# A change to a kernel

A Trainium2 kernel in raw Bass. Each change is traced through the code before it is run; then its result is given, and at the end why.

## The inputs

From the reference program:

~~~python
kernel_name = 'mk_conv_attn_hybrid_d2_conv_nhwc256_r4_432037'
~~~

The reference program's inputs, by name, type and shape:

~~~text
x: float32 [4, 16, 16, 64]
L0_conv_offset_w: float32 [3, 3, 64, 27]
L0_conv_offset_b: float32 [1, 1, 1, 27]
L0_conv_dcn_weight: float32 [64, 64, 3, 3]
L1_attn_w_qkv: float32 [768, 64]
L1_attn_w_out: float32 [64, 256]
L1_attn_b_out: float32 [64]
L1_attn_w1: float32 [256, 64]
L1_attn_wv: float32 [256, 64]
L1_attn_w2: float32 [64, 256]
L1_attn_ln1_g: float32 [64]
L1_attn_ln1_b: float32 [64]
L1_attn_ln2_g: float32 [64]
L1_attn_ln2_b: float32 [64]
L1_ffn_U_i: float32 [64, 64]
L1_ffn_V_i: float32 [64, 64]
L1_ffn_b_i: float32 [64]
L1_ffn_U_f: float32 [64, 64]
L1_ffn_V_f: float32 [64, 64]
L1_ffn_b_f: float32 [64]
L1_ffn_U_c: float32 [64, 64]
L1_ffn_V_c: float32 [64, 64]
L1_ffn_b_c: float32 [64]
L1_ffn_U_o: float32 [64, 64]
L1_ffn_V_o: float32 [64, 64]
L1_ffn_b_o: float32 [64]
~~~

## The kernel

This version passes the check below. Parts that the changes do not touch are left out, as marked.

~~~python
from contextlib import ExitStack
import numpy as np
import concourse.bass as bass
from concourse import mybir
F32 = mybir.dt.float32
BF16 = mybir.dt.bfloat16
ALU = mybir.AluOpType
ACT = mybir.ActivationFunctionType
AX = mybir.AxisListType
P = 128
B, SIDE, C = 4, 16, 64
N = SIDE * SIDE
TAPS = 9
OFFS = 3 * TAPS
OFFS2 = 2 * OFFS
ZC = TAPS * C // 2
HALVES = N // P
HEADS, HD = 8, 32
HG = HEADS * HD // P
HPG = HEADS // HG
DFF = 256
FT = DFF // P
TT = 32
NT = N // TT
STEPS = TT
HC = C // 2
CHUNK = 16
HATS_AT = 3
FIRST = QUERIES = -5
BLOCKS = -4
EXP_TABLE = 0
HEADS_0 = 13
HEADS_1 = 20
PROJECT = 21
PROJECTED = GELU_TABLE = 22
WIDEN, GELU, GATED = 23, 24, 25
NARROW, NARROWED = 26, 27
NORM_1, NORM_2 = 24, 29
TOKENS = 30
AGGR = (23, 28, 31)
CELL_INPUT = 32
CELL_READY = 33
LEAD = 34
OUT_LAG = 2
GN_EPS = LN_EPS = 1e-5
COLS_LOAD = 4608
COLS_GROUPS = 4096
COLS_LN = 5632
COLS_TURN = 256
COLS_TURNED = 2048
COLS_EARLY = 1000
COLS_STEP = 2000
COLS_TABLE = 1500
K_ID, K_PAIR = 0, P
K_BASE = K_PAIR + P
K_GRID = K_BASE + HALVES * TAPS * 2
K_END = K_GRID + SIDE
CW_OW, CW_OB = 0, TAPS * OFFS2
CW_END = CW_OB + 1
AW_QKV, AW_OUT, AW_W1, AW_WV = 0, 768, 768 + HG * C, 768 + HG * C + DFF
AW_W2 = AW_WV + DFF
AW_BO = AW_W2 + FT * C
AW_END = AW_BO + 1
LW_V, LW_U, LW_END = 0, 3 * C, 6 * C
VEC_BO, VEC_G1, VEC_B1, VEC_G2, VEC_B2 = range(5)
def hybrid_kernel(nc, x_fm2, x_fm, conv_w, dcn_w, attn_w, lstm_w, vecs, consts, out):
    ctx = ExitStack()
    with ctx:
        def sb(name, shape, dt=F32):
            return ctx.enter_context(nc.sbuf_tensor(name, shape, dt))
        def bank(name):
            return ctx.enter_context(nc.psum_tensor(name, [P, 512], F32))
        def sem(name):
            return ctx.enter_context(nc.semaphore(name))
        X2 = sb("X2", [P, 2, N])
        X = sb("X", [C, B, N])
        CW = sb("CW", [P, CW_END])
        DW = sb("DW", [P, 2, TAPS * C])
        AW = sb("AW", [P, AW_END])
        LW = sb("LW", [C + 1, LW_END])
        VEC = sb("VEC", [P, 5, C])
        K = sb("K", [P, K_END])
# ... lines 83 to 86 left out
        OW = CW[:, CW_OW:CW_OB].rearrange("p (t o) -> p t o", t=TAPS)
        OB = CW[0:OFFS2, CW_OB:CW_OB + 1]
# ... lines 89 to 94 left out
        XN = sb("XN", [P, 2, SIDE + 2, SIDE + 2])
        XC = sb("XC", [P, 2, N])
        OM = sb("OM", [OFFS2, 2, N])
        POS = sb("POS", [P, 2, B, TAPS, HALVES])
        MK = sb("MK", [P, B, TAPS, HALVES])
        HAT = sb("HAT", [P, 2, B, TAPS, HALVES, SIDE])
        A = sb("A", [P, 4, HALVES, N])
        AT = sb("AT", [P, 4, 2, HALVES, P])
        Z = sb("Z", [P, 2, B, TAPS, C])
# ... lines 104 to 108 left out
        Y = sb("Y", [P, NT, C])
        YB = sb("YB", [P, NT, C])
        TB = sb("TB", [P, NT, C])
        YF = sb("YF", [P, B, N])
        KF = sb("KF", [P, HG, B, N])
        V = sb("V", [P, B, HALVES, HEADS * HD])
        QB = sb("QB", [P, HG, B, HPG, TT])
        nmax = sb("nmax", [P, 2])
        rsum = sb("rsum", [P, 2])
        rinv = sb("rinv", [P, 2])
        E = sb("E", [P, 2, N])
        ET = sb("ET", [P, 2, HALVES, P])
        O = sb("O", [P, HG, B, TT])
        AY = sb("AY", [P, P])
        R1 = sb("R1", [P, C])
        R2 = sb("R2", [P, C])
        X1 = sb("X1", [P, C])
        GE = sb("GE", [P, FT, P])
        FF = sb("FF", [P, FT, P])
        st = sb("st", [P, 3, 6])
        mv = sb("mv", [P, 3, 2])
        rs = sb("rs", [P, 3, 1])
        half_neg = sb("half_neg", [P, NT])
        T1 = sb("T1", [P, NT, C])
        LN3 = sb("LN3", [P, C])
        XT = sb("XT", [C + 1, NT, B, TT])
        VW = sb("VW", [P, 3, C])
        UW = sb("UW", [C + 1, 3, C])
        H = sb("H", [P, STEPS, B])
        HF = sb("HF", [C, B, TT])
        SA = sb("SA", [C, 2, B, 3])
        TO = sb("TO", [C, B])
        OUT = sb("OUT", [P, 2, C])
        scrap = sb("scrap", [1, 1])
        FB = sb("FB", [P, 512], BF16)
        banks = [bank(f"bank{i}") for i in range(8)]
        b_misc, b_om, b_omt = banks[0], banks[1], banks[2]
        b_z = banks[3:8] + banks[0:1]
        b_at = banks[1:4]
        b_cv = banks[4:6]
        b_t0 = (banks[0], banks[6])
        b_ig, b_o, b_fill, b_s0, b_s1, b_et, b_pv, b_t = banks
        b_s = [b_s0, b_s1]
        b_v = [b_t, b_ig, b_o, b_pv]
        b_w = [b_pv, b_t]
        CS = b_o[C:P, 0:3 * B].rearrange("p (b q) -> p b q", q=3)
        TC = b_o[C:P, 3 * B:4 * B]
        ld_x, ld_x1, ld_cw, ld_dw, ld_aw, ld_lw, ld_k, ld_v, zeroed, fb_zero, cs_zero = (sem(n) for n in (
            "ld_x", "ld_x1", "ld_cw", "ld_dw", "ld_aw", "ld_lw", "ld_k", "ld_v", "zeroed", "fb_zero", "cs_zero"))
        v_link = sem("v_link")
        p_link = sem("p_link")
        gn_sent, gn_avg, gn_var, gn_rs, xn_done, xc_done = (sem(n) for n in (
            "gn_sent", "gn_avg", "gn_var", "gn_rs", "xn_done", "xc_done"))
        om_mm, om_low, om_sb, omt_done, mask_act, dist, hat_abs, hat_act = (sem(n) for n in (
            "om_mm", "om_low", "om_sb", "omt_done", "mask_act", "dist", "hat_abs", "hat_act"))
        z_mm, z_sb, a_done, at_mm, at_sb, cv_mm, t0f_done = (sem(n) for n in (
            "z_mm", "z_sb", "a_done", "at_mm", "at_sb", "cv_mm", "t0f_done"))
        t0_mm, t0_sb, ln0_st, ln0_mv, ln0_rs, y_done, yt_mm, yf_done = (sem(n) for n in (
            "t0_mm", "t0_sb", "ln0_st", "ln0_mv", "ln0_rs", "y_done", "yt_mm", "yf_done"))
        k_mm, k_sb, v_mm, v_sb, yb_done = (sem(n) for n in ("k_mm", "k_sb", "v_mm", "v_sb", "yb_done"))
        q_mm, q_done, s_mm, s_max, e_done, e_inv, e_norm, et_mm, et_sb, pv_mm, o_done, o_act = (sem(n) for n in (
            "q_mm", "q_done", "s_mm", "s_max", "e_done", "e_inv", "e_norm", "et_mm", "et_sb", "pv_mm", "o_done", "o_act"))
        yf_mm = sem("yf_mm")
        y_mm, r_done, ay_done, h_mm, ge_done, ff_done, ff_mm, t_mv, t_rs, t1_done, ln3_done, xt_mm, xt_done = (
            sem(n) for n in ("y_mm", "r_done", "ay_done", "h_mm", "ge_done", "ff_done", "ff_mm", "t_mv",
                             "t_rs", "t1_done", "ln3_done", "xt_mm", "xt_done"))
        t_link = sem("t_link")
        st_done = sem("st_done")
        tp_link = sem("tp_link")
        lw_done, ig_mm, o_mm, gates, o_gate, u_done, cell, tanh_c, h_done = (sem(n) for n in (
            "lw_done", "ig_mm", "o_mm", "gates", "o_gate", "u_done", "cell", "tanh_c", "h_done"))
        hf_done, out_mm, out_add, stored = (sem(n) for n in ("hf_done", "out_mm", "out_add", "stored"))
        block = ctx.enter_context(nc.Block())
        GROUPS = [(b, k) for b in range(B) for k in range(TAPS)]
        UNITS = [(hg, b) for hg in range(HG) for b in range(B)]
        NU = len(UNITS)
        VHEADS = 6
        LAST = NT * STEPS
        def start(m):
            return m * STEPS - LEAD
        def at(g):
            return [(m, g - start(m)) for m in range(NT) if FIRST <= g - start(m) < LEAD]
        def leaving(g):
            m, o = divmod(g - OUT_LAG, STEPS)
            return m - 1 if o == 0 and 1 <= m <= NT else None
        VALUES_AT = (QUERIES, QUERIES + 1, 0, 1)
        VALUES_OUT_AT = (QUERIES, QUERIES + 1, 2, 3)
        EVERY = range(start(0) + FIRST, LAST + OUT_LAG + 2)
        @block.sync
        def _(sp):
            sp.dma_start(X2[:], x_fm2).then_inc(ld_x, 16)
            sp.dma_start(CW[:], conv_w).then_inc(ld_cw, 16)
            sp.dma_start(DW[:], dcn_w).then_inc(ld_dw, 16)
            sp.dma_start(AW[:], attn_w).then_inc(ld_aw, 16)
            sp.dma_start(VEC[:], vecs.rearrange("(o v) c -> o v c", o=1).to_broadcast([P, 5, C])).then_inc(ld_v, 16)
            for m in range(NT):
                sp.wait_ge(out_add, m + 1)
                if m >= 1:
                    sp.wait_ge(stored, 16 * m)
                sp.dma_start(out[m], OUT[:, m % 2, :]).then_inc(stored, 16)
            sp.wait_ge(stored, NT * 16)
        @block.gpsimd
        def _(pool):
            def link(ins, n=[0]):
                n[0] += 1
                ins.then_inc(p_link, 1)
                pool.wait_ge(p_link, n[0])
            nc.gpsimd.memset(XN[:], 0.0).then_inc(zeroed, 1)
            nc.gpsimd.memset(half_neg[:], -0.5).then_inc(zeroed, 1)
            nc.gpsimd.memset(H[:], 0.0).then_inc(zeroed, 1)
            nc.gpsimd.memset(VW[:], 0.0).then_inc(zeroed, 1)
            nc.gpsimd.memset(XT[:], 1.0).then_inc(zeroed, 1)
            nc.gpsimd.memset(SA[:], 1.0).then_inc(zeroed, 1)
            nc.gpsimd.memset(YF[:], 0.0).then_inc(zeroed, 1)
            nc.gpsimd.memset(AY[:], 0.0).then_inc(zeroed, 1)
            nc.gpsimd.memset(QB[:], 0.0).then_inc(zeroed, 1)
            pool.wait_ge(zeroed, 9)
            nc.gpsimd.memset(SA[:, 0, :, 0], 0.0).then_inc(zeroed, 1)
            pool.wait_ge(gn_var, 1)
            link(nc.gpsimd.tensor_scalar(gvar[:], gvar[:], GN_EPS, None, ALU.add))
            nc.gpsimd.tensor_tensor(grs[:, :, 0], gvar[:, :, 0], half_neg[:, 0:2], ALU.pow).then_inc(gn_rs, 1)
            pool.wait_ge(ld_lw, 16)
            for g, s in ((0, 0.5), (1, 1.0), (2, 0.5)):
                nc.gpsimd.tensor_scalar(VW[0:C, g, :], LW[0:C, LW_V + C * g:LW_V + C * (g + 1)], 0.5 * s, None,
                                        ALU.mult).then_inc(lw_done, 1)
                nc.gpsimd.tensor_scalar(UW[:, g, :], LW[:, LW_U + C * g:LW_U + C * (g + 1)], s, None,
                                        ALU.mult).then_inc(lw_done, 1)
            for i in range(2):
                half = slice(4 * i, 4 * i + 4)
                pool.wait_ge(ln0_mv, 4 * (i + 1))
                link(nc.gpsimd.tensor_scalar(rs0[:, half, 0], mv0[:, half, 1], LN_EPS, None, ALU.add))
                nc.gpsimd.tensor_tensor(rs0[:, half, 0], rs0[:, half, 0], half_neg[:, half], ALU.pow).then_inc(ln0_rs, 1)
            pool.wait_ge(ld_v, 16)
            pool.wait_ge(t0_sb, 2)
            nc.gpsimd.tensor_tensor(TB[:], T0[:], VEC[:, VEC_B2:VEC_B2 + 1, :].to_broadcast([P, NT, C]),
                                    ALU.add).then_inc(yb_done, 1)
            pool.wait_ge(y_done, NT)
            nc.gpsimd.tensor_tensor(YB[:], Y[:], VEC[:, VEC_BO:VEC_BO + 1, :].to_broadcast([P, NT, C]),
                                    ALU.add).then_inc(yb_done, 1)
            for g in EVERY:
                for m, o in at(g):
                    if o in AGGR:
                        j = AGGR.index(o)
                        i = 3 * m + j + 1
                        pool.wait_ge(t_mv, i)
                        nc.gpsimd.tensor_scalar(rs[:, j, :], mv[:, j, 1:2], LN_EPS, None, ALU.add).then_inc(tp_link, 1)
                        pool.wait_ge(tp_link, i)
                        nc.gpsimd.tensor_tensor(rs[:, j, :], rs[:, j, :], half_neg[:, 0:1], ALU.pow).then_inc(t_rs, 1)
                if g > 0 and g % STEPS == 0 and g < LAST:
                    m = g // STEPS - 1
                    if m >= 1:
                        pool.wait_ge(out_mm, m)
                    pool.wait_ge(h_done, g)
                    nc.gpsimd.tensor_copy(HF[:, :, 0:STEPS - 1], H[0:C, 1:STEPS, :].rearrange("p s b -> p b s")
                                          ).then_inc(hf_done, 1)
                    nc.gpsimd.tensor_copy(HF[:, :, STEPS - 1], H[0:C, 0, :]).then_inc(hf_done, 1)
        @block.tensor
        def _(pe):
            def fill(cols, idle):
                while cols >= 128:
                    n = min(cols, 512)
                    nc.tensor.matmul(idle[:, 0:n], FB[:, 0:P], FB[:, 0:n], start=True, stop=True)
                    cols -= n
# ... lines 272 to 286 left out
            def z(i):
                b, pt = divmod(i, 2)
                if i >= 3:
                    pe.wait_ge(z_sb, 2 * (i - 2))
                for m in range(2):
                    nc.tensor.matmul(b_z[2 * (i % 3) + m][:, 0:ZC],
                                     XC[:, b // 2, P * pt:P * (pt + 1)], DW[:, b % 2, ZC * m:ZC * (m + 1)],
                                     start=True, stop=True).then_inc(z_mm, 1)
# ... lines 295 to 306 left out
            def turn(g):
                pe.wait_ge(a_done, g + 1)
                if g == 0:
                    pe.wait_ge(dist, 1)
                if g >= 3:
                    pe.wait_ge(at_sb, g - 2)
                for pt in range(2):
                    for h in range(HALVES):
                        q = 2 * pt + h
                        mm = nc.tensor.transpose(b_at[g % 3][:, P * q:P * (q + 1)],
                                                 A[:, g % 4, h, P * pt:P * (pt + 1)], ident)
                mm.then_inc(at_mm, 1)
            def gather(g):
                b, k = GROUPS[g]
                pe.wait_ge(at_sb, g + 1)
                if g == 0:
                    pe.wait_ge(z_sb, 4 * B)
                if k == 0 and b >= 2:
                    pe.wait_ge(t0f_done, 2 * (b - 1))
                for pt in range(2):
                    mm = nc.tensor.matmul(b_cv[b % 2][C * pt:C * (pt + 1), 0:N], Z[:, pt, b, k, :],
                                          AT[:, g % 4, pt, :, :], start=(k == 0), stop=(k == TAPS - 1))
                mm.then_inc(cv_mm, 1)
            for g in range(len(GROUPS) + 1):
                if g < len(GROUPS):
                    turn(g)
                if g >= 1:
                    gather(g - 1)
            pe.wait_ge(t0f_done, 2 * B)
            for n in range(NT):
                mm = nc.tensor.transpose(b_t0[n // 4][:, C * (n % 4):C * (n % 4 + 1)],
                                         T0F[:, n, :, :].rearrange("p b t -> p (b t)"), ident[0:C, 0:C])
                if n % 4 == 3:
                    mm.then_inc(t0_mm, 1)
            fill(COLS_LN, banks[7])
            for i in range(2):
                for n in range(4 * i, 4 * i + 4):
                    pe.wait_ge(y_done, n + 1)
                    mm = nc.tensor.transpose(banks[1 + i][0:C, P * (n % 4):P * (n % 4 + 1)], Y[:, n, :], ident)
                    fill(COLS_TURN, banks[7])
                mm.then_inc(yt_mm, 1)
            fill(COLS_TURNED, banks[7])
            pe.wait_ge(ld_aw, 16)
            pe.wait_ge(zeroed, 10)
            pe.wait_ge(yf_done, 2)
            for i in range(4):
                hg, m = divmod(i, 2)
                nc.tensor.matmul(banks[3 + i][:], AW[:, AW_QKV + 256 + P * hg:AW_QKV + 256 + P * (hg + 1)],
                                 YF[:, 2 * m:2 * m + 2, :], start=True, stop=True).then_inc(k_mm, 1)
            def values(b):
                if b == 3:
                    pe.wait_ge(k_sb, 4)
                for h in range(HALVES):
                    mm = nc.tensor.matmul(b_v[b][:, 256 * h:256 * (h + 1)], YF[:, b, P * h:P * (h + 1)],
                                          AW[:, AW_QKV + 512:AW_QKV + 768], start=True, stop=True)
                mm.then_inc(v_mm, 1)
            def queries(m):
                if m >= 1:
                    pe.wait_ge(et_sb, NU * m)
                else:
                    pe.wait_ge(k_sb, 3)
                for hg in range(HG):
                    mm = nc.tensor.matmul(b_et[:, P * hg:P * (hg + 1)], AW[:, AW_QKV + P * hg:AW_QKV + P * (hg + 1)],
                                          YF[:, :, TT * m:TT * (m + 1)], start=True, stop=True)
                mm.then_inc(q_mm, 1)
                return 4 * HG * P
            def scores(m, u):
                hg, b = UNITS[u]
                i = NU * m + u
                if b == 0:
                    pe.wait_ge(q_done, NU * m + HPG * (hg + 1))
                if i >= 2:
                    pe.wait_ge(e_done, i - 1)
                else:
                    pe.wait_ge(k_sb, 4)
                nc.tensor.matmul(b_s[i % 2][:, 0:N], QB[:, hg, b, :, :].rearrange("p h t -> p (h t)"), KF[:, hg, b, :],
                                 start=True, stop=True).then_inc(s_mm, 1)
                return 4 * N
            def turn_probs(m, u):
                i = NU * m + u
                if u == 0:
                    pe.wait_ge(q_done, NU * (m + 1))
                elif i >= 1:
                    pe.wait_ge(et_sb, i)
                pe.wait_ge(e_norm, i + 1)
                for h in range(HALVES):
                    mm = nc.tensor.transpose(b_et[:, P * h:P * (h + 1)], E[:, i % 2, P * h:P * (h + 1)], ident)
                mm.then_inc(et_mm, 1)
                return 4 * P
# ... lines 396 to 413 left out
            def project(m):
                pe.wait_ge(o_done, VHEADS * (m + 1))
                pe.wait_ge(o_act, (HEADS - VHEADS) * (m + 1))
                for hg in range(HG):
                    mm = nc.tensor.matmul(b_t[0:C, 0:P], AW[:, AW_OUT + C * hg:AW_OUT + C * (hg + 1)],
                                          O[:, hg, :, :], start=(hg == 0), stop=(hg == HG - 1))
                mm.then_inc(yf_mm, 1)
                for hg in range(HG):
                    mm = nc.tensor.matmul(b_pv[:, 0:C], O[:, hg, :, :].rearrange("p b t -> p (b t)"),
                                          AW[:, AW_OUT + C * hg:AW_OUT + C * (hg + 1)], start=(hg == 0), stop=(hg == HG - 1))
                mm.then_inc(y_mm, 1)
                return 4 * HG * 2 * P
            def widen(m):
                pe.wait_ge(ay_done, m + 1)
                for half, dst in enumerate((b_t, b_pv)):
                    if half == 1:
                        pe.wait_ge(r_done, 2 * m + 1)
                    for j in range(FT):
                        w = AW_W1 + P * (FT * half + j)
                        mm = nc.tensor.matmul(dst[:, P * j:P * (j + 1)], AW[:, w:w + P], AY[:], start=True, stop=True)
                    mm.then_inc(h_mm, 1)
                return 4 * 2 * FT * P
            def narrow(m):
                for j in range(FT):
                    pe.wait_ge(ff_done, FT * m + j + 1)
                    if j == 0:
                        pe.wait_ge(ge_done, m + 1)
                    mm = nc.tensor.matmul(b_t[:, 0:C], FF[:, j, :], AW[:, AW_W2 + C * j:AW_W2 + C * (j + 1)],
                                          start=(j == 0), stop=(j == FT - 1))
                mm.then_inc(ff_mm, 1)
                return 4 * FT * P
            def turn_input(m):
                pe.wait_ge(ln3_done, m + 1)
                nc.tensor.transpose(b_t[0:C, 0:P], LN3[:], ident).then_inc(xt_mm, 1)
                return 2 * P
            def turn_states(m):
                pe.wait_ge(hf_done, 2 * (m + 1))
                pe.wait_ge(xt_done, min(m + 2, NT))
                nc.tensor.transpose(b_t[:, 0:C], HF[:].rearrange("p b s -> p (b s)"), ident[0:C, 0:C]).then_inc(out_mm, 1)
                return 2 * P
# ... lines 454 to 462 left out
                        cols += scores(m, (o + ahead) // 2)
                    if o in range(3, 3 + 2 * NU, 2):
                        cols += turn_probs(m, (o - 3) // 2)
                    if o in range(5, 5 + 2 * NU, 2):
                        cols += weigh(m, (o - 5) // 2)
                    if o == PROJECT:
                        cols += project(m)
                    if o == WIDEN:
                        cols += widen(m)
                    if o == NARROW:
                        cols += narrow(m)
                    if o == CELL_INPUT:
                        cols += turn_input(m)
                if leaving(g) is not None:
                    cols += turn_states(leaving(g))
                return cols
            def preload(s, gate, dst, width, off, first):
                m, c = divmod(s // CHUNK, STEPS // CHUNK)
                o = dst[0:C, 0:CHUNK * width].rearrange("p (s q) -> p s q", q=width)[:, :, off:off + B]
                r = XT[:, m, :, CHUNK * c:CHUNK * (c + 1)].rearrange("p b s -> p s b")
                nc.tensor.matmul(o, UW[:, gate, :], r, start=first, stop=True, skip_group_check=True)
            def preload_ig(s):
                if s >= 1:
                    pe.wait_ge(gates, s)
                pe.wait_ge(xt_done, s // STEPS + 1)
                preload(s, 0, b_ig, 2 * B, 0, True)
                preload(s, 1, b_ig, 2 * B, B, False)
            for g in EVERY:
                if g == 0:
                    pe.wait_ge(lw_done, 6)
                    pe.wait_ge(zeroed, 10)
                    preload_ig(0)
                if 0 <= g < LAST:
                    sc = g % CHUNK
                    if g >= 1:
                        pe.wait_ge(h_done, g)
                    for gate in range(2):
                        for r in (slice(0, HC), slice(HC, C)):
                            mm = nc.tensor.matmul(b_ig[r, 8 * sc + 4 * gate:8 * sc + 4 * gate + 4], VW[:, gate, r],
                                                  H[:, g % STEPS, :], start=False, stop=True, skip_group_check=True)
                    mm.then_inc(ig_mm, 1)
                    cols = 0
                    if sc == 0:
                        preload(g, 2, b_o, B, 0, True)
                        cols = 4 * CHUNK * B
                    nc.tensor.matmul(b_o[0:C, 4 * sc:4 * sc + 4], VW[:, 2, :], H[:, g % STEPS, :], start=False,
                                     stop=True, skip_group_check=True).then_inc(o_mm, 1)
                else:
                    cols = 0
                cols += beside(g)
                if any(o in (EXP_TABLE, GELU_TABLE) for _, o in at(g)):
                    cols -= COLS_TABLE
                if 0 <= g < LAST:
                    if (g + 1) % CHUNK == 0 and g + 1 < LAST:
                        fill(COLS_STEP // 3 - cols, b_fill)
                        preload_ig(g + 1)
                    else:
                        fill(COLS_STEP - cols, b_fill)
                elif start(0) + HEADS_1 <= g < 0:
                    fill(COLS_EARLY - cols, b_fill)
        @block.scalar
        def _(act):
# ... lines 525 to 532 left out
            def z_out(i):
                b, pt = divmod(i, 2)
                for m in range(2):
                    act.wait_ge(z_mm, 2 * i + m + 1)
                    nc.scalar.copy(Z[:, pt, b, :, :].rearrange("p k f -> p (k f)")[:, ZC * m:ZC * (m + 1)],
                                   b_z[2 * (i % 3) + m][:, 0:ZC]).then_inc(z_sb, 1)
# ... lines 539 to 542 left out
            z_out(0)
            act.wait_ge(omt_done, 1)
            for i in range(4):
                j, h = divmod(i, 2)
                src = b_omt[:, OFFS2 * i:OFFS2 * (i + 1)].rearrange("p (b o) -> p b o", b=2)[:, :, 18:27]
                nc.scalar.activation(MK[:, 2 * j:2 * j + 2, :, h], src, ACT.Tanh, scale=0.5).then_inc(mask_act, 1)
            def hats_abs(b):
                v = HAT[:, :, b, :, :, :].rearrange("p d k h v -> p d (k h v)")
                act.wait_ge(dist, b + 1)
                nc.scalar.activation(v, v, ACT.Abs).then_inc(hat_abs, 1)
            def hats_relu(b):
                v = HAT[:, :, b, :, :, :].rearrange("p d k h v -> p d (k h v)")
                act.wait_ge(hat_abs, b + 1)
                nc.scalar.activation(v, v, ACT.Relu, bias=1.0, scale=-1.0).then_inc(hat_act, 1)
            z_out(1)
            z_out(2)
            hats_abs(0)
            hats_relu(0)
            for i in range(3, 2 * B):
                z_out(i)
            for g, (b, k) in enumerate(GROUPS):
                if k == HATS_AT and b + 1 < B:
                    hats_abs(b + 1)
                if k == HATS_AT + 2 and b + 1 < B:
                    hats_relu(b + 1)
                act.wait_ge(at_mm, g + 1)
                if g >= 4:
                    act.wait_ge(cv_mm, g - 3)
                nc.scalar.copy(AT[:, g % 4, :, :, :].rearrange("p a h q -> p (a h q)"), b_at[g % 3][:]
                               ).then_inc(at_sb, 1)
            act.wait_ge(zeroed, 10)
            act.wait_ge(t0_mm, 2)
            nc.scalar.copy(T0[:, 4:8, :].rearrange("p n c -> p (n c)"), b_t0[1][:, 0:4 * C]).then_inc(t0_sb, 1)
            act.wait_ge(ln0_st, 1)
            nc.scalar.copy(T0[:, 0:4, :].rearrange("p n c -> p (n c)"), b_t0[0][:, 0:4 * C]).then_inc(t0_sb, 1)
            for i in range(2):
                act.wait_ge(yt_mm, i + 1)
                nc.scalar.copy(YF[0:C, :, P * i:P * (i + 1)].rearrange("p b (n t) -> p n b t", n=4),
                               banks[1 + i][0:C, :].rearrange("p (n b t) -> p n b t", n=4, b=B)).then_inc(yf_done, 1)
            for i in range(4):
                hg, m = divmod(i, 2)
                act.wait_ge(k_mm, i + 1)
                nc.scalar.copy(KF[:, hg, 2 * m:2 * m + 2, :].rearrange("p b q -> p (b q)"), banks[3 + i][:]
                               ).then_inc(k_sb, 1)
            def blocks(m, hg, heads):
                act.wait_ge(q_mm, m + 1)
                if m >= 1:
                    act.wait_ge(s_mm, NU * m)
                for h in heads:
                    r = slice(HD * h, HD * (h + 1))
                    nc.scalar.mul(QB[r, hg, :, h, :], b_et[r, P * hg:P * (hg + 1)].rearrange("p (b t) -> p b t", b=B),
                                  HD ** -0.5).then_inc(q_done, 1)
            def exponents(m, u):
                i = NU * m + u
                act.wait_ge(s_max, i + 1)
                if i >= 2:
                    act.wait_ge(et_mm, i - 1)
                nc.scalar.activation(E[:, i % 2, :], b_s[i % 2][:, 0:N], ACT.Exp, bias=nmax[:, i % 2:i % 2 + 1],
                                     accum_out=rsum[:, i % 2:i % 2 + 1]).then_inc(e_done, 1)
            def turned(m, u):
                i = NU * m + u
                act.wait_ge(et_mm, i + 1)
                if i >= 2:
                    act.wait_ge(pv_mm, i - 1)
                nc.scalar.copy(ET[:, i % 2, :, :].rearrange("p h q -> p (h q)"), b_et[:, 0:N]).then_inc(et_sb, 1)
            def head_out(m, hg, h):
                act.wait_ge(pv_mm, NU * m + B * (hg + 1))
                if m >= 1:
                    act.wait_ge(y_mm, m)
                r = slice(HD * h, HD * (h + 1))
                nc.scalar.copy(O[r, hg, :, :], b_w[hg][r, :].rearrange("p (b h t) -> p b h t", b=B, h=HPG)[:, :, h, :]
                               ).then_inc(o_act, 1)
            def table_for(function):
                nc.scalar.activation(scrap[:], half_neg[0:1, 0:1], function)
            def gelu(m):
                act.wait_ge(h_mm, 2 * m + 1)
                nc.scalar.activation(GE[:].rearrange("p j q -> p (j q)"), b_t[:, 0:FT * P], ACT.Gelu).then_inc(ge_done, 1)
            act.wait_ge(zeroed, 10)
            for g in EVERY:
                if 0 <= g < LAST:
                    sc = g % CHUNK
                    act.wait_ge(ig_mm, g + 1)
                    nc.scalar.activation(SA[:, 0, :, 1:3].rearrange("p b g -> p g b"),
                                         b_ig[0:C, 8 * sc:8 * sc + 8].rearrange("p (g b) -> p g b", g=2),
                                         ACT.Tanh).then_inc(gates, 1)
                    act.wait_ge(o_mm, g + 1)
                    nc.scalar.activation(TO[:], b_o[0:C, 4 * sc:4 * sc + 4], ACT.Tanh).then_inc(o_gate, 1)
                    act.wait_ge(cell, g + 1)
                    nc.scalar.activation(TC, CS[:, :, 2], ACT.Tanh, scale=0.5).then_inc(tanh_c, 1)
                for m, o in at(g):
                    if o in range(BLOCKS, 0):
                        hg, part = divmod(o - BLOCKS, 2)
                        blocks(m, hg, range(2 * part, 2 * part + 2))
                    if o == EXP_TABLE:
                        table_for(ACT.Exp)
                    if o in range(1, 1 + 2 * NU, 2):
                        exponents(m, (o - 1) // 2)
                    if m == 0 and o in VALUES_OUT_AT[2:]:
                        b = VALUES_OUT_AT.index(o)
                        act.wait_ge(v_mm, b + 1)
                        nc.scalar.copy(V[:, b, :, :].rearrange("p h d -> p (h d)"), b_v[b][:]).then_inc(v_sb, 1)
                    if o in range(4, 4 + 2 * NU, 2):
                        turned(m, (o - 4) // 2)
                    if o == HEADS_1:
                        head_out(m, 1, 2)
                        head_out(m, 1, 3)
                    if o == GELU_TABLE:
                        table_for(ACT.Gelu)
                    if o == GELU:
                        gelu(m)
        @block.vector
        def _(dve):
            def link(ins, n=[0]):
                n[0] += 1
                ins.then_inc(v_link, 1)
                dve.wait_ge(v_link, n[0])
            nc.vector.memset(FB[:], 0.0).then_inc(fb_zero, 1)
            dve.wait_ge(ld_x, 16)
            for j in range(2):
                ins = nc.vector.bn_stats(gstat[:, j, :], X2[:, j, :])
            link(ins)
            for j in range(2):
                ins = nc.vector.bn_aggr(gmv[:, j, :], gstat[:, j, :])
            link(ins)
            nc.vector.tensor_copy(gme[:, :, 0:1], gmv[:, :, 0:1]).then_inc(gn_sent, 1)
            link(nc.vector.tensor_tensor(gsq[:], gmv[:, :, 0:1], gmv[:, :, 0:1], ALU.mult))
            nc.vector.tensor_tensor(gme[:, :, 1:2], gsq[:], gmv[:, :, 1:2], ALU.add).then_inc(gn_sent, 1)
            dve.wait_ge(gn_avg, 1)
            link(nc.vector.tensor_copy(gmv[:].rearrange("p j s -> p (j s)"), b_misc[:, 0:4]))
            link(nc.vector.tensor_tensor(gsq[:], gmv[:, :, 0:1], gmv[:, :, 0:1], ALU.mult))
            nc.vector.tensor_tensor(gvar[:], gmv[:, :, 1:2], gsq[:], ALU.subtract).then_inc(gn_var, 1)
            dve.wait_ge(zeroed, 10)
            dve.wait_ge(gn_rs, 1)
            for j in range(2):
                nc.vector.tensor_scalar(XN[:, j, 1:SIDE + 1, 1:SIDE + 1],
                                        X2[:, j, :].rearrange("p (y x) -> p y x", y=SIDE),
                                        gmv[:, j, 0:1], grs[:, j, :], ALU.subtract, ALU.mult).then_inc(xn_done, 1)
            for j in range(2):
                dve.wait_ge(om_low, j + 1)
                nc.vector.tensor_tensor(OM[:, j, :], b_om[C:C + OFFS2, N * j:N * (j + 1)], OM[:, j, :], ALU.add
                                        ).then_inc(om_sb, 1)
            dve.wait_ge(ld_k, 16)
            dve.wait_ge(omt_done, 1)
            dve.wait_ge(mask_act, 4)
            for i in range(4):
                j, h = divmod(i, 2)
                src = b_omt[:, OFFS2 * i:OFFS2 * (i + 1)].rearrange("p (b o) -> p b o", b=2)[:, :, 0:18].rearrange(
                    "p b (k d) -> p b k d", d=2)
                for bb in range(2):
                    ins = nc.vector.tensor_tensor(POS[:, :, 2 * j + bb, :, h].rearrange("p d k -> p k d"),
                                                  src[:, bb], base[:, h], ALU.add)
            link(ins)
            pos = POS[:].rearrange("p d b k h -> p (d b k h)")
            nc.vector.tensor_scalar(MK[:], MK[:], 0.5, 0.5, ALU.mult, ALU.add)
            link(nc.vector.tensor_scalar(pos, pos, 0.0, float(SIDE + 1), ALU.max, ALU.min))
            def distances(b):
                kh = TAPS * HALVES
                p_b = POS[:, :, b, :, :].rearrange("p d k h -> p d (k h)")
                nc.vector.tensor_tensor(HAT[:, :, b, :, :, :].rearrange("p d k h v -> p d (k h) v"),
                                        p_b[:, :, :, None].to_broadcast([P, 2, kh, SIDE]),
                                        grid[:, None, None, :].to_broadcast([P, 2, kh, SIDE]),
                                        ALU.subtract).then_inc(dist, 1)
            def masked(b):
                dve.wait_ge(hat_act, b + 1)
                v = HAT[:, 0, b, :, :, :].rearrange("p k h v -> p (k h) v")
                m = MK[:, b, :, :].rearrange("p k h -> p (k h)")
                link(nc.vector.tensor_tensor(v, v, m[:, :, None].to_broadcast([P, TAPS * HALVES, SIDE]), ALU.mult))
            def sampled(b):
                dve.wait_ge(cv_mm, TAPS * (b + 1))
                if b == 0:
                    dve.wait_ge(ld_x1, 16)
                low, high = (b_cv[b % 2][C * i:C * (i + 1), 0:N].rearrange("p (n t) -> p n t", t=TT) for i in range(2))
                nc.vector.tensor_tensor(T0F[:, :, b, :], low, X[:, b, :].rearrange("p (n t) -> p n t", t=TT), ALU.add
                                        ).then_inc(t0f_done, 1)
                dve.wait_ge(t0f_done, 2 * b + 1)
                nc.vector.tensor_tensor(T0F[:, :, b, :], high, T0F[:, :, b, :], ALU.add).then_inc(t0f_done, 1)
# ... lines 719 to 753 left out
            def values_out(b):
                dve.wait_ge(v_mm, b + 1)
                nc.vector.tensor_copy(V[:, b, :, :].rearrange("p h d -> p (h d)"), b_v[b][:]).then_inc(v_sb, 1)
            def largest(m, u):
                i = NU * m + u
                dve.wait_ge(s_mm, i + 1)
                nc.vector.tensor_reduce(nmax[:, i % 2:i % 2 + 1], b_s[i % 2][:, 0:N], AX.X, ALU.max, negate=True
                                        ).then_inc(s_max, 1)
            def inverse_sum(m, u):
                i = NU * m + u
                dve.wait_ge(e_done, i + 1)
                nc.vector.reciprocal(rinv[:, i % 2:i % 2 + 1], rsum[:, i % 2:i % 2 + 1]).then_inc(e_inv, 1)
            def normalised(m, u):
                i = NU * m + u
                dve.wait_ge(e_inv, i + 1)
                nc.vector.tensor_scalar(E[:, i % 2, :], E[:, i % 2, :], rinv[:, i % 2:i % 2 + 1], None, ALU.mult
                                        ).then_inc(e_norm, 1)
            def head_out(m, hg, h):
                dve.wait_ge(pv_mm, NU * m + B * (hg + 1))
                r = slice(HD * h, HD * (h + 1))
                nc.vector.tensor_copy(O[r, hg, :, :], b_w[hg][r, :].rearrange("p (b h t) -> p b h t", b=B, h=HPG)[:, :, h, :]
                                      ).then_inc(o_done, 1)
            def gated(m, j):
                dve.wait_ge(ge_done, m + 1)
                dve.wait_ge(h_mm, 2 * m + 2)
                nc.vector.tensor_tensor(FF[:, j, :], b_pv[:, P * j:P * (j + 1)], GE[:, j, :], ALU.mult
                                        ).then_inc(ff_done, 1)
            def norm_stats(m, j, src):
                nc.vector.bn_stats(st[:, j, :], src).then_inc(st_done, 1)
            def norm_aggr(m, j):
                dve.wait_ge(st_done, 3 * m + j + 1)
                nc.vector.bn_aggr(mv[:, j, :], st[:, j, :]).then_inc(t_mv, 1)
            def norm_apply(m, j, dst, src):
                dve.wait_ge(t_rs, 3 * m + j + 1)
                return nc.vector.tensor_scalar(dst, src, mv[:, j, 0:1], rs[:, j, :], ALU.subtract, ALU.mult)
            def first(g):
                for m, o in at(g):
                    if m == 0 and o in VALUES_OUT_AT[:2]:
                        values_out(VALUES_OUT_AT.index(o))
                    if m == 0 and o == VALUES_OUT_AT[-1] + 3:
                        dve.wait_ge(v_sb, B)
                        nc.vector.memset(CS, 0.0).then_inc(cs_zero, 1)
                    if m == 0 and o in range(0, 2 * NU, 2):
                        largest(m, o // 2)
                    if m > 0 and o in range(1, 1 + 2 * NU, 2):
                        largest(m, (o - 1) // 2)
                    if o in range(2, 2 + 2 * NU, 2):
                        inverse_sum(m, (o - 2) // 2)
                    if o == AGGR[0]:
                        dve.wait_ge(r_done, 2 * m + 1)
                        norm_stats(m, 0, R1[:])
                    if o == NORM_1:
                        norm_apply(m, 0, X1[:], R1[:]).then_inc(t_link, 1)
                    if o == NARROWED:
                        dve.wait_ge(ff_mm, m + 1)
                        dve.wait_ge(t_link, 5 * m + 3)
                        nc.vector.tensor_tensor(R2[:], b_t[:, 0:C], X1[:], ALU.add).then_inc(r_done, 1)
                    if o == NORM_2:
                        norm_apply(m, 1, R2[:], R2[:]).then_inc(t_link, 1)
                    if o == TOKENS:
                        dve.wait_ge(t_link, 5 * m + 5)
                        nc.vector.tensor_tensor(T1[:, m, :], R2[:], TB[:, m, :], ALU.add).then_inc(t1_done, 1)
                    if o == CELL_INPUT:
                        norm_apply(m, 2, LN3[:], T1[:, m, :]).then_inc(ln3_done, 1)
                    if o == CELL_READY:
                        dve.wait_ge(xt_mm, m + 1)
                        nc.vector.tensor_copy(XT[0:C, m, :, :].rearrange("p b t -> p (b t)"), b_t[0:C, 0:P]
                                              ).then_inc(xt_done, 1)
                if g == LAST:
                    dve.wait_ge(h_done, LAST)
                    dve.wait_ge(out_mm, NT - 1)
                    nc.vector.tensor_copy(HF[:, :, 0:STEPS - 1], H[0:C, 1:STEPS, :].rearrange("p s b -> p b s")
                                          ).then_inc(hf_done, 1)
                    nc.vector.tensor_copy(HF[:, :, STEPS - 1], H[0:C, 0, :]).then_inc(hf_done, 1)
                if leaving(g - 1) is not None:
                    m = leaving(g - 1)
# ... lines 830 to 834 left out
            def second(g):
                for m, o in at(g):
                    if o == HEADS_1:
                        head_out(m, 1, 0)
                    if o == PROJECTED:
                        dve.wait_ge(yf_mm, m + 1)
                        nc.vector.tensor_scalar(AY[0:C, :], b_t[0:C, 0:P], AW[0:C, AW_BO:AW_BO + 1], None, ALU.add
                                                ).then_inc(ay_done, 1)
                    if o == AGGR[0]:
                        norm_aggr(m, 0)
                    if o == GATED:
                        gated(m, 0)
                    if o == AGGR[1]:
                        norm_aggr(m, 1)
                    if o == AGGR[2]:
                        norm_aggr(m, 2)
            def third(g):
                for m, o in at(g):
                    if o == GATED:
                        gated(m, 1)
                    if o in range(2, 2 + 2 * NU, 2):
                        normalised(m, (o - 2) // 2)
                    if o in range(HEADS_0, HEADS_0 + 2 * HPG, 2):
                        head_out(m, 0, (o - HEADS_0) // 2)
                    if o == HEADS_1:
                        head_out(m, 1, 1)
                    if o == PROJECTED:
                        dve.wait_ge(y_mm, m + 1)
                        nc.vector.tensor_tensor(R1[:], b_pv[:, 0:C], YB[:, m, :], ALU.add).then_inc(r_done, 1)
                    if o == NORM_1:
                        dve.wait_ge(t_link, 5 * m + 1)
                        nc.vector.tensor_tensor(X1[:], X1[:], VEC[:, VEC_G1, :], ALU.mult).then_inc(t_link, 1)
                    if o == GATED:
                        dve.wait_ge(t_link, 5 * m + 2)
                        nc.vector.tensor_tensor(X1[:], X1[:], VEC[:, VEC_B1, :], ALU.add).then_inc(t_link, 1)
                    if o == NARROWED:
                        dve.wait_ge(r_done, 2 * m + 2)
                        norm_stats(m, 1, R2[:])
                    if o == NORM_2:
                        dve.wait_ge(t_link, 5 * m + 4)
                        nc.vector.tensor_tensor(R2[:], R2[:], VEC[:, VEC_G2, :], ALU.mult).then_inc(t_link, 1)
                    if o == TOKENS:
                        dve.wait_ge(t1_done, m + 1)
                        norm_stats(m, 2, T1[:, m, :])
            for g in EVERY:
                cell_step = 0 <= g < LAST
                first(g)
                if cell_step:
                    if g >= 1:
                        dve.wait_ge(h_done, g)
                    else:
                        dve.wait_ge(cs_zero, 1)
                    nc.vector.scalar_tensor_tensor(out=SA[:, 1, :, 2], in0=H[0:C, g % STEPS, :], scalar=0.5,
                                                   in1=CS[:, :, 2], op0=ALU.mult, op1=ALU.mult).then_inc(u_done, 1)
                second(g)
                if cell_step:
                    dve.wait_ge(gates, g + 1)
                    dve.wait_ge(u_done, g + 1)
                    nc.vector.tensor_tensor_scan(CS.rearrange("p b q -> p (b q)"),
                                                 SA[:, 0, :, :].rearrange("p b q -> p (b q)"),
                                                 SA[:, 1, :, :].rearrange("p b q -> p (b q)"), 0.0,
                                                 op0=ALU.mult, op1=ALU.add).then_inc(cell, 1)
                third(g)
                if cell_step:
                    dve.wait_ge(tanh_c, g + 1)
                    dve.wait_ge(o_gate, g + 1)
                    if g % STEPS == 0 and g >= STEPS:
                        dve.wait_ge(hf_done, 2 * (g // STEPS))
                    nc.vector.scalar_tensor_tensor(out=H[0:C, (g + 1) % STEPS, :], in0=TO[:], scalar=1.0, in1=TC,
                                                   op0=ALU.add, op1=ALU.mult).then_inc(h_done, 1)
def shape_constants():
    k = np.zeros((P, K_END), np.float32)
    p = np.arange(P)
    k[p, K_ID + p] = 1.0
    k[:, K_PAIR:K_PAIR + P] = np.where(p[:, None] // 2 == p[None, :] // 2, 0.5, 0.0)
    base = np.zeros((P, HALVES, TAPS, 2), np.float32)
    for h in range(HALVES):
        for t in range(TAPS):
            base[:, h, t, 0] = (P * h + p) // SIDE + 1 + t // 3 - 1
            base[:, h, t, 1] = p % SIDE + 1 + t % 3 - 1
    k[:, K_BASE:K_GRID] = base.reshape(P, 36)
    k[:, K_GRID:K_GRID + SIDE] = np.arange(1, SIDE + 1)
    return k
def packed(i):
    f = {n: np.asarray(a) for n, a in i.items()}
    x = f["x"].reshape(B // 2, 2, N, C)
    a = {}
    a["x_fm2"] = np.ascontiguousarray(x.transpose(1, 3, 0, 2).reshape(P, 2, N))
    a["x_fm"] = np.ascontiguousarray(f["x"].reshape(B, N, C).transpose(2, 0, 1))
    cw = np.zeros((P, CW_END), np.float32)
    ow = f["L0_conv_offset_w"].reshape(TAPS, C, OFFS).transpose(1, 0, 2)
# ... lines 926 to 951 left out
def kernel(**inputs):
    import concourse.bacc as _bacc
    from concourse.bass_utils import run_bass_kernel_spmd as _run
    nc = _bacc.Bacc("TRN2", target_bir_lowering=False, num_devices=1)
    arrays = packed(inputs)
    args = [nc.dram_tensor(f"in_{n}", a.shape, F32, kind="ExternalInput").ap() for n, a in arrays.items()]
    out = nc.dram_tensor("out_0_dram", (NT, P, C), F32, kind="ExternalOutput").ap()
    hybrid_kernel(nc, *args, out)
    r = _run(nc, [{f"in_{n}": a for n, a in arrays.items()}], core_ids=[0])
    tiles = r.results[0]["out_0_dram"].reshape(NT, B, TT, C)
    return tiles.transpose(1, 0, 2, 3).reshape(B, SIDE, SIDE, C)
~~~

## The check

Each version is built for the chip and then run in the instruction-level simulator with its race detector on. The run must end, and the outputs must be finite and agree with the reference within bounds. A version can fail by a data race, a semaphore race, a deadlock, NaN or inf, wrong values, a read of memory that it has not written, or a refusal by the build. The simulator fills memory that was never written with NaN and refuses most reads of bytes that still belong to an earlier tile.

## Change 1, to the kernel above

~~~diff
--- before.py
+++ after.py
@@ -136,7 +136,7 @@
         UW = sb("UW", [C + 1, 3, C])
         H = sb("H", [P, STEPS, B])
         HF = sb("HF", [C, B, TT])
-        SA = sb("SA", [C, 2, B, 3])
+        SA = sb("SA", [C, B, 3])
         TO = sb("TO", [C, B])
         OUT = sb("OUT", [P, 2, C])
         scrap = sb("scrap", [1, 1])
@@ -153,6 +153,7 @@
         b_w = [b_pv, b_t]
         CS = b_o[C:P, 0:3 * B].rearrange("p (b q) -> p b q", q=3)
         TC = b_o[C:P, 3 * B:4 * B]
+        GT = b_o[C:P, 4 * B:7 * B].rearrange("p (b q) -> p b q", q=3)
         ld_x, ld_x1, ld_cw, ld_dw, ld_aw, ld_lw, ld_k, ld_v, zeroed, fb_zero, cs_zero = (sem(n) for n in (
             "ld_x", "ld_x1", "ld_cw", "ld_dw", "ld_aw", "ld_lw", "ld_k", "ld_v", "zeroed", "fb_zero", "cs_zero"))
         v_link = sem("v_link")
@@ -223,7 +224,6 @@
             nc.gpsimd.memset(AY[:], 0.0).then_inc(zeroed, 1)
             nc.gpsimd.memset(QB[:], 0.0).then_inc(zeroed, 1)
             pool.wait_ge(zeroed, 9)
-            nc.gpsimd.memset(SA[:, 0, :, 0], 0.0).then_inc(zeroed, 1)
             pool.wait_ge(gn_var, 1)
             link(nc.gpsimd.tensor_scalar(gvar[:], gvar[:], GN_EPS, None, ALU.add))
             nc.gpsimd.tensor_tensor(grs[:, :, 0], gvar[:, :, 0], half_neg[:, 0:2], ALU.pow).then_inc(gn_rs, 1)
@@ -347,7 +347,7 @@
                 mm.then_inc(yt_mm, 1)
             fill(COLS_TURNED, banks[7])
             pe.wait_ge(ld_aw, 16)
-            pe.wait_ge(zeroed, 10)
+            pe.wait_ge(zeroed, 9)
             pe.wait_ge(yf_done, 2)
             for i in range(4):
                 hg, m = divmod(i, 2)
@@ -490,7 +490,7 @@
             for g in EVERY:
                 if g == 0:
                     pe.wait_ge(lw_done, 6)
-                    pe.wait_ge(zeroed, 10)
+                    pe.wait_ge(zeroed, 9)
                     preload_ig(0)
                 if 0 <= g < LAST:
                     sc = g % CHUNK
@@ -570,7 +570,7 @@
                     act.wait_ge(cv_mm, g - 3)
                 nc.scalar.copy(AT[:, g % 4, :, :, :].rearrange("p a h q -> p (a h q)"), b_at[g % 3][:]
                                ).then_inc(at_sb, 1)
-            act.wait_ge(zeroed, 10)
+            act.wait_ge(zeroed, 9)
             act.wait_ge(t0_mm, 2)
             nc.scalar.copy(T0[:, 4:8, :].rearrange("p n c -> p (n c)"), b_t0[1][:, 0:4 * C]).then_inc(t0_sb, 1)
             act.wait_ge(ln0_st, 1)
@@ -617,12 +617,12 @@
             def gelu(m):
                 act.wait_ge(h_mm, 2 * m + 1)
                 nc.scalar.activation(GE[:].rearrange("p j q -> p (j q)"), b_t[:, 0:FT * P], ACT.Gelu).then_inc(ge_done, 1)
-            act.wait_ge(zeroed, 10)
+            act.wait_ge(zeroed, 9)
             for g in EVERY:
                 if 0 <= g < LAST:
                     sc = g % CHUNK
                     act.wait_ge(ig_mm, g + 1)
-                    nc.scalar.activation(SA[:, 0, :, 1:3].rearrange("p b g -> p g b"),
+                    nc.scalar.activation(GT[:, :, 1:3].rearrange("p b g -> p g b"),
                                          b_ig[0:C, 8 * sc:8 * sc + 8].rearrange("p (g b) -> p g b", g=2),
                                          ACT.Tanh).then_inc(gates, 1)
                     act.wait_ge(o_mm, g + 1)
@@ -671,7 +671,7 @@
             link(nc.vector.tensor_copy(gmv[:].rearrange("p j s -> p (j s)"), b_misc[:, 0:4]))
             link(nc.vector.tensor_tensor(gsq[:], gmv[:, :, 0:1], gmv[:, :, 0:1], ALU.mult))
             nc.vector.tensor_tensor(gvar[:], gmv[:, :, 1:2], gsq[:], ALU.subtract).then_inc(gn_var, 1)
-            dve.wait_ge(zeroed, 10)
+            dve.wait_ge(zeroed, 9)
             dve.wait_ge(gn_rs, 1)
             for j in range(2):
                 nc.vector.tensor_scalar(XN[:, j, 1:SIDE + 1, 1:SIDE + 1],
@@ -792,7 +792,7 @@
                         values_out(VALUES_OUT_AT.index(o))
                     if m == 0 and o == VALUES_OUT_AT[-1] + 3:
                         dve.wait_ge(v_sb, B)
-                        nc.vector.memset(CS, 0.0).then_inc(cs_zero, 1)
+                        nc.vector.memset(b_o[C:P, 0:7 * B], 0.0).then_inc(cs_zero, 1)
                     if m == 0 and o in range(0, 2 * NU, 2):
                         largest(m, o // 2)
                     if m > 0 and o in range(1, 1 + 2 * NU, 2):
@@ -884,15 +884,15 @@
                         dve.wait_ge(h_done, g)
                     else:
                         dve.wait_ge(cs_zero, 1)
-                    nc.vector.scalar_tensor_tensor(out=SA[:, 1, :, 2], in0=H[0:C, g % STEPS, :], scalar=0.5,
+                    nc.vector.scalar_tensor_tensor(out=SA[:, :, 2], in0=H[0:C, g % STEPS, :], scalar=0.5,
                                                    in1=CS[:, :, 2], op0=ALU.mult, op1=ALU.mult).then_inc(u_done, 1)
                 second(g)
                 if cell_step:
                     dve.wait_ge(gates, g + 1)
                     dve.wait_ge(u_done, g + 1)
                     nc.vector.tensor_tensor_scan(CS.rearrange("p b q -> p (b q)"),
-                                                 SA[:, 0, :, :].rearrange("p b q -> p (b q)"),
-                                                 SA[:, 1, :, :].rearrange("p b q -> p (b q)"), 0.0,
+                                                 GT.rearrange("p b q -> p (b q)"),
+                                                 SA[:].rearrange("p b q -> p (b q)"), 0.0,
                                                  op0=ALU.mult, op1=ALU.add).then_inc(cell, 1)
                 third(g)
                 if cell_step:
~~~

### Trace

1. The diff, hunk by hunk.
- `SA` shrinks from [64, 2, 4, 3] to [64, 4, 3]; it keeps only the second scan operand.
- New view `GT = b_o[C:P, 4*B:7*B]`: PSUM bank 1 (`b_o`), partitions 64..127, columns 16..27.
- Pool: the memset `SA[:, 0, :, 0] = 0` is removed, and with it the tenth increment of `zeroed`.
- PE (two places), ACT (two places), DVE (one place): `wait_ge(zeroed, 10)` becomes 9.
- ACT: the gate Tanh writes `GT[:, :, 1:3]` instead of `SA[:, 0, :, 1:3]`.
- DVE: the `cs_zero` memset grows from `CS` (columns 0..11) to `b_o[C:P, 0:28]`.
- DVE: `scalar_tensor_tensor` writes `SA[:, :, 2]`; the scan reads `GT` and `SA[:]` and writes `CS`.

2. `zeroed`. Nine memsets remain, each `.then_inc(zeroed, 1)`: XN, half_neg, H, VW, XT, SA, YF, AY, QB. The final value is 9, so `>= 9` is met only when all nine are complete. All five printed waits of 10 are changed. A wait of 10 left in the omitted ranges would hang; those lines are left out and the diff shows no hunk there. The removed block carried no wait; `pool.wait_ge(zeroed, 9)` stays.

3. Values of the scan. Before, the first operand per b was (0, gate0, gate1) and the second (1, 1, u). Now `GT[:, b, 0]` sits at columns 16, 19, 22, 25, inside `0:7*B` = 0:28, and is zeroed by the memset. The Tanh writes columns 17-18, 20-21, 23-24, 26-27 only, so the zeros stay unless a matmul covers them. `SA[:]` is memset to 1.0 and only `[:, :, 2]` is rewritten. Both operands flatten to [64, 12]. The arithmetic is unchanged.

4. Does a matmul overwrite `GT`? `values(2)` writes all of `b_v[2]` = `b_o`, before `v_mm` reaches 3; ACT copies it out and raises `v_sb`; the memset follows `dve.wait_ge(v_sb, B)`. With `start(0)` = -34, the memset is at o = 3 + 3 = 6, g = -28. Later PE writes: `preload(g, 2, b_o, B, 0, True)` targets `dst[0:C, 0:64]` with `UW[:, 2, :]` of 64 columns, and the step matmul targets `b_o[0:C, 4*sc:4*sc+4]` with `VW[:, 2, :]` of 64 columns. Both stay on partitions 0..63. The Trainium skill, page "PSUM — Partial Sum Buffer", states that a `first_mm` clears bits, not data, on the quadrants written. Data on partitions 64..127 survives.

5. Operand legality. The scan's tensor inputs are `GT` (PSUM) and `SA` (SBUF); `CS` is the output. The same page allows a VectorE instruction one tensor input from PSUM, and this has one. The comparison of start partitions concerns SBUF inputs, and only one is left. All PSUM writes are fp32. The Tanh reads partitions 0..63 of bank 0 and writes 64..127 of bank 1; both start on a quadrant boundary with 64 partitions. A write shifted the other way stands in `TC`-reading code; for ScalarE the Trainium skill does not say more, so a small build risk remains.

6. Steady-state order on the bytes of `GT`. Write at step g, read by the scan at g: `dve.wait_ge(gates, g + 1)` closes it. Read at g-1, write at g: ACT executes `act.wait_ge(cell, g)` in step g-1 before it reaches step g, and `cell` is raised by the scan itself. At g = 1 that is `cell >= 1`, at g = 255 `cell >= 255`. Both directions are ordered.

7. First write: is the memset of columns 16..27 ordered before the Tanh at g = 0? Only DVE waits on `cs_zero` directly, at g = 0, so a chain is needed. ACT waits `ig_mm >= 1`. PE before that runs `preload_ig(0)` with `pe.wait_ge(xt_done, 1)`; `xt_done` comes from the DVE copy at o = 33, g = -1, issued long after the memset at g = -28. ACT also waits `s_max` values raised by later DVE instructions, for example `largest(0, 3)` issued directly after the memset. These are completions of later instructions on the DVE's in-order queue, with dozens of instructions and waits between. The Tanh writes columns the memset also writes, so the pair depends on queue order rather than on `cs_zero`. It is very probably ordered; the read of `GT[:, :, 0]` by the scan is closed by `dve.wait_ge(cs_zero, 1)`.

8. Bank and quadrant. The Tanh now writes bank 1, quadrants 2 and 3, from ACT. Which other engine touches bank 1, partitions 64..127, in step g? DVE does three times:
- `scalar_tensor_tensor(out=SA[:, :, 2], in0=H[...], in1=CS[:, :, 2])` reads columns 2, 5, 8, 11;
- the scan reads `GT` and writes `CS`;
- the last `scalar_tensor_tensor` reads `TC`, columns 12..15.
The scan is ordered by `gates` and `cell` (step 6). The `TC` read of step g-1 raises `h_done` to g; PE waits `h_done >= g`, raises `ig_mm` to g+1, and ACT waits for that. Ordered.

9. The `CS` read of step g against the Tanh of step g. The DVE instruction waits only `dve.wait_ge(h_done, g)`, or `cs_zero >= 1` at g = 0, plus whatever `first(g)` waits for. The Tanh waits only `act.wait_ge(ig_mm, g + 1)`. ACT never waits on `u_done`; its only reader is `dve.wait_ge(u_done, g + 1)`. DVE waits on `gates` only after the `CS` read.
- g = 0: DVE proceeds from g = -1 through `first(0)`; PE waits `xt_done >= 1`, `lw_done >= 6`, raises `ig_mm` = 1. `xt_done` precedes the `CS` read on DVE, so it says nothing about it.
- g = 1: both branches start from `h_done` = 1. DVE runs `first(1)` (o = 3 for m = 1, `largest(1, 1)`, a 256-column reduce behind `s_mm`), then the read. PE runs four small matmuls, then ACT writes. No edge joins the branches, and the reduce moves the read toward the ACT write.
- g = 255: `at(255)` is empty, both start from `h_done` = 255, again with no edge.
Before the change the Tanh wrote SBUF, and the only ACT access to these quadrants in a cell step was the `TC` instruction, behind `cell`, which follows `u_done`.

10. Do disjoint columns excuse it? Columns 17..27 against 2..11 share no byte. The Trainium skill, page "PSUM — Partial Sum Buffer", states that any two different engines on one bank and quadrant collide, disjoint columns included, and that guards go by bank × quadrant. ACT write and DVE read on bank 1, quadrants 2-3, are therefore an unordered conflict in every one of the 256 steps. The PE write to `b_o[0:C]` and the `TO` Tanh read lie in quadrants 0-1 and do not meet the new write.

11. Weighing. Semaphore counts agree, the values are preserved, no unwritten byte is read, and the operands look legal. The fault that follows from printed lines is step 9: the ScalarE write of `GT` and the VectorE read of `CS[:, :, 2]` in one bank and quadrant pair with no semaphore between them, first at g = 0 and on every step after. The memset order of step 7 is a weaker, second suspicion of the same kind. A pass remains possible if the conflict is reported only on overlap in time. The forecast is a data race, as a PSUM bank conflict.

Verdict before the run: it fails with a data race (chance of passing: 30 in 100).

### Result

The version failed with a data race.

~~~text
PsumBankConflict: PSUM bank conflict (core 0): Activation WRITE(bank1) and the earlier DVE READ(bank1) both use PSUM bank 1, partitions 64-95, and nothing orders them: the earlier instruction is DVE instruction #156 and engine Activation is only synchronized with DVE instructions through #154.
Prior Instruction I-6425 : DVE TensorScalarPtr wait:S[cs_zero]>=1 out=[dt.float32@SA_set+2:[[12, 64], [3, 4]]] in=[dt.float32@H_set:[[128, 64], [1, 4]], 0.5, dt.float32@bank1_set+32770:[[512, 64], [3, 4]]] op0=AluOpType.mult reverse0=False op1=AluOpType.mult reverse1=False apply_transpose=False is_tensor_scalar_addr=False is_scalar_tensor_tensor=True is_tensor_tensor_scan=False negate_second_output=False  update:S[u_done]++1
Current Instruction I-4104 : ACT Activation wait:S[ig_mm]>=1 out=[dt.float32@bank1_set+32785:[[512, 64], [1, 2], [3, 4]]] in=[dt.float32@bank0_set:[[512, 64], [1, 8]], 0, 1, 0] func=ActivationFunctionType.Tanh  update:S[gates]++1
~~~

## Trying a fix

Step 9 found it: `I-4104`, the gate Tanh behind `ig_mm` >= 1, writes `GT` on bank 1 from partition 64, unordered with `I-6425`, DVE #156, reading `CS[:, :, 2]`; ACT knows DVE through #154. The Tanh has to wait for that read, which raises `u_done`.

~~~diff
--- before.py
+++ after.py
@@ -623,4 +623,5 @@
                     sc = g % CHUNK
                     act.wait_ge(ig_mm, g + 1)
+                    act.wait_ge(u_done, g + 1)
                     nc.scalar.activation(GT[:, :, 1:3].rearrange("p b g -> p g b"),
                                          b_ig[0:C, 8 * sc:8 * sc + 8].rearrange("p (g b) -> p g b", g=2),
~~~

`u_done` >= g + 1 puts every Tanh write behind that step's `CS` read; at g = 0 that read waits for `cs_zero`, so the wide memset is ordered too. Later reads of `TC` were ordered through `h_done`. The new wait could close a cycle only if `first(g)` needed a gate Tanh of step g. No printed line does, and ACT already waited for `cell` before its other work. The left-out lines keep a small risk. Chance of passing: 91 in 100.

The patched version passed the check.

The run confirms that `u_done` orders the pair at every step and closes no cycle, left-out lines included; it was not run on a chip. The wait cures the fault and keeps `GT` in PSUM. It gives up the overlap of both gate Tanhs with `first(g)` and the `CS` read. The forecast's "before its other work" is too wide: the `TO` Tanh precedes the `cell` wait. By the code, `dve.wait_ge(gates, g + 1)` before the read would order it too; untried.

## Why change 1 failed

The Trainium skill, page "PSUM — Partial Sum Buffer", guards PSUM by bank × quadrant whatever the columns, and the check asks for the same order between two engines. In the original kernel the gate Tanh wrote SBUF, and ScalarE's one access to these quadrants in a cell step, the `TC` instruction, stood behind `act.wait_ge(cell, g + 1)`, which follows `u_done`.

That page reports that on trn2 such an overlap raises `PSUM_COLLISION`, and that the colliding reader mostly gets wrong data while a write colliding only with a read landed intact, so the `CS` read on a chip is exposed whenever the two coincide (not run on a chip).

The trace in hindsight. Steps 9 and 10 decided it: the same pair, bank and first trip as the message. The failing run got as far as the cell steps, which settles step 5's build doubt, and the patched version's pass settles step 2's, which rested on left-out lines. Step 11's doubt that only overlap in time is reported is settled: missing order suffices. Step 7's second suspicion was not reported: the memset at g = -28 lies well before the last VectorE instructions that ScalarE was synchronized with at g = 0. In the patched version `u_done`, raised behind `cs_zero`, orders that pair as well.

To carry over. When an operand moves from SBUF into spare columns of a PSUM bank, list every other engine's access to that bank and quadrant, and find a semaphore chain for each pair even where the columns are disjoint.
